# Layer-norm statistics on VectorE: paired-column bn_stats, a shorter variance chain, and the step schedule reordered around them

A Trainium2 kernel in raw Bass, reviewed for correctness before it was run.

## The reference

~~~python
import numpy as np
import jax
import jax.numpy as jnp
def _softmax(x, axis=-1):
    return jax.nn.softmax(x, axis=axis)
def _gelu(x):
    return jax.nn.gelu(x, approximate=True)
def _silu(x):
    return jax.nn.silu(x)
def _sigmoid(x):
    return jax.nn.sigmoid(x)
def _layernorm(x, axis=-1, eps=1e-05):
    m = jnp.mean(x, axis=axis, keepdims=True)
    v = jnp.var(x, axis=axis, keepdims=True)
    return (x - m) / jnp.sqrt(v + eps)
def _scatter_add(tgt, idx, src, axis=0):
    return tgt.at[idx].add(src)
def _segment_sum(src, seg, n):
    return jax.ops.segment_sum(src, seg, n)
kernel_name = 'mk_metaformer_d1_conv_nchw512_r2_04bee0'
def setup_inputs(seed: int=0):
    np.random.seed(seed)
    _w = jnp.asarray
    def _rec_inputs():
        import jax
        import jax.numpy as jnp
        _gk = jax.random.key(seed)
        x = 1.508e-05 + 1 * jax.random.normal(jax.random.fold_in(_gk, 1), (8, 256, 64, 64), jnp.float32)
        return x
    x = _rec_inputs()
    def _L0_conv_setup():
        import jax, jax.numpy as jnp
        import numpy as np
        CHANNELS = [256, 128, 64, 32]
        key = jax.random.key(seed)
        x = jax.random.normal(key, (8, 256, 64, 64), dtype=jnp.float32)
        return {'x': x, 'ind': 0}
    _L0_conv_all = _L0_conv_setup()
    _L0_conv_in = {k: v for k, v in _L0_conv_all.items() if k in ()}
    del _L0_conv_all
    def _L0_ffn_setup():
        import jax, jax.numpy as jnp
        import numpy as np
        MARK_AX, OP_ADD, OP_SUB = (0, 1, 2)
        ALU_LO, ALU_HI = (16, 32)
        AX_CARRY_LO, AX_CARRY_HI = (48, 32)
        OPCODE_BASE = 40
        OUTPUT_LO, OUTPUT_HI, CARRY = (64, 72, 80)
        NIB_A, NIB_B, OP_START = (0, 1, 10)
        RESULT, CARRY_OUT = (50, 101)
        GE_POS, GE_DIM = (8, 80)
        OPC_ADD, OPC_SUB = (25, 26)
        B, S, D = (8, 2048, 256)
        def _decode_nibble(x, base):
            return jnp.argmax(x[..., base:base + 16] > 0.5, axis=-1).astype(x.dtype)
        def _pipeline(h, W, b):
            for i in range(3):
                h = jnp.einsum('bspd,od->bspo', h, W[i]) + b[i]
                if i < 2:
                    h = jax.nn.relu(h)
            return h
        key = jax.random.key(seed)
        kx, k1, k2, k3, k4 = jax.random.split(key, 5)
        x_bd = jax.random.uniform(kx, (B, S, D), dtype=jnp.float32)
        Wa = jax.random.normal(k1, (3, GE_DIM, GE_DIM), dtype=jnp.float32) * 0.05
        ba = jax.random.normal(k2, (3, GE_DIM), dtype=jnp.float32) * 0.05
        Ws = jax.random.normal(k3, (3, GE_DIM, GE_DIM), dtype=jnp.float32) * 0.05
        bs = jax.random.normal(k4, (3, GE_DIM), dtype=jnp.float32) * 0.05
        return {'x_bd': x_bd, 'Wa': Wa, 'ba': ba, 'Ws': Ws, 'bs': bs}
    _L0_ffn_all = _L0_ffn_setup()
    _L0_ffn_in = {k: v for k, v in _L0_ffn_all.items() if k in ('Wa', 'ba', 'Ws', 'bs')}
    del _L0_ffn_all
    return {'x': x, 'L0_ffn_Wa': _L0_ffn_in['Wa'], 'L0_ffn_ba': _L0_ffn_in['ba'], 'L0_ffn_Ws': _L0_ffn_in['Ws'], 'L0_ffn_bs': _L0_ffn_in['bs']}
def reference(x, L0_ffn_Wa, L0_ffn_ba, L0_ffn_Ws, L0_ffn_bs):
    import jax
    import jax.numpy as jnp
    def _L0_conv_ref(x, ind):
        import jax, jax.numpy as jnp
        import numpy as np
        CHANNELS = [256, 128, 64, 32]
        C = CHANNELS[ind]
        assert x.shape[1] == C
        kernel = jnp.full((C, 1, 3, 3), 1.0 / 9.0, dtype=x.dtype)
        out = jax.lax.conv_general_dilated(x, kernel, window_strides=(1, 1), padding=((1, 1), (1, 1)), feature_group_count=C, dimension_numbers=('NCHW', 'OIHW', 'NCHW'))
        return out
    def _L0_ffn_ref(x_bd, Wa, ba, Ws, bs):
        import jax, jax.numpy as jnp
        import numpy as np
        MARK_AX, OP_ADD, OP_SUB = (0, 1, 2)
        ALU_LO, ALU_HI = (16, 32)
        AX_CARRY_LO, AX_CARRY_HI = (48, 32)
        OPCODE_BASE = 40
        OUTPUT_LO, OUTPUT_HI, CARRY = (64, 72, 80)
        NIB_A, NIB_B, OP_START = (0, 1, 10)
        RESULT, CARRY_OUT = (50, 101)
        GE_POS, GE_DIM = (8, 80)
        OPC_ADD, OPC_SUB = (25, 26)
        B, S, D = (8, 2048, 256)
        def _decode_nibble(x, base):
            return jnp.argmax(x[..., base:base + 16] > 0.5, axis=-1).astype(x.dtype)
        def _pipeline(h, W, b):
            for i in range(3):
                h = jnp.einsum('bspd,od->bspo', h, W[i]) + b[i]
                if i < 2:
                    h = jax.nn.relu(h)
            return h
        x = x_bd
        Bsz, seq, _ = x.shape
        x_ge = jnp.zeros((Bsz, seq, GE_POS, GE_DIM), dtype=x.dtype)
        x_ge = x_ge.at[..., 0, NIB_A].set(_decode_nibble(x, ALU_LO))
        x_ge = x_ge.at[..., 1, NIB_A].set(_decode_nibble(x, ALU_HI))
        x_ge = x_ge.at[..., 0, NIB_B].set(_decode_nibble(x, AX_CARRY_LO))
        x_ge = x_ge.at[..., 1, NIB_B].set(_decode_nibble(x, AX_CARRY_HI))
        x_ge = x_ge.at[..., :, OP_START + OPC_ADD].set(x[..., OPCODE_BASE + OPC_ADD][..., None])
        x_ge = x_ge.at[..., :, OP_START + OPC_SUB].set(x[..., OPCODE_BASE + OPC_SUB][..., None])
        mark = x[..., MARK_AX] > 0.5
        m_add = mark & (x[..., OP_ADD] > 0.5)
        m_sub = mark & ~(x[..., OP_ADD] > 0.5) & (x[..., OP_SUB] > 0.5)
        active = (m_add | m_sub).astype(x.dtype)
        y_add = _pipeline(x_ge, Wa, ba)
        y_sub = _pipeline(x_ge, Ws, bs)
        y = jnp.where(m_add[..., None, None], y_add, jnp.where(m_sub[..., None, None], y_sub, x_ge))
        res_lo = jnp.clip(jnp.round(y[..., 0, RESULT]), 0, 15).astype(jnp.int32)
        res_hi = jnp.clip(jnp.round(y[..., 1, RESULT]), 0, 15).astype(jnp.int32)
        oh_lo = jax.nn.one_hot(res_lo, 16, dtype=x.dtype) * active[..., None]
        oh_hi = jax.nn.one_hot(res_hi, 16, dtype=x.dtype) * active[..., None]
        carry = (jnp.round(y[..., 1, CARRY_OUT]) > 0.5).astype(x.dtype) * active
        out = x
        out = out.at[..., OUTPUT_LO:OUTPUT_LO + 16].add(2.0 * oh_lo)
        out = out.at[..., OUTPUT_HI:OUTPUT_HI + 16].add(2.0 * oh_hi)
        out = out.at[..., CARRY].add(carry)
        return out
    def _gn(v, G=32, eps=1e-05):
        B_, C_, H_, W_ = v.shape
        g = v.reshape(B_, G, C_ // G, H_, W_)
        m = jnp.mean(g, axis=(2, 3, 4), keepdims=True)
        s = jnp.var(g, axis=(2, 3, 4), keepdims=True)
        return ((g - m) / jnp.sqrt(s + eps)).reshape(v.shape)
    def _ln_c(v, eps=1e-06):
        m = jnp.mean(v, axis=1, keepdims=True)
        s = jnp.var(v, axis=1, keepdims=True)
        return (v - m) / jnp.sqrt(s + eps)
    def _ln_t(v, eps=1e-05):
        m = jnp.mean(v, axis=-1, keepdims=True)
        s = jnp.var(v, axis=-1, keepdims=True)
        return (v - m) / jnp.sqrt(s + eps)
    def _to_tokens(v):
        B_, C_, H_, W_ = v.shape
        return v.reshape(B_, C_, H_ * W_).transpose(0, 2, 1)
    def _from_tokens(t, like):
        B_, C_, H_, W_ = like.shape
        return t.transpose(0, 2, 1).reshape(B_, C_, H_, W_)
    x = x + _L0_conv_ref(_ln_c(x), 0)
    t = _to_tokens(x)
    t = t + _L0_ffn_ref(_ln_t(t), L0_ffn_Wa, L0_ffn_ba, L0_ffn_Ws, L0_ffn_bs)
    x = _from_tokens(t, x)
    return x
_drawn_inputs = setup_inputs
def setup_inputs(seed=0):
    import zlib
    import numpy as np
    out = dict(_drawn_inputs(seed))
    spreads = {}
    factors = {}
    for name, (base, spread) in spreads.items():
        noise = np.random.default_rng([zlib.crc32(name.encode()), seed]).standard_normal(out[name].shape)
        drawn = base * np.exp(spread * noise) if base else spread * noise
        out[name] = jnp.asarray(drawn.astype(out[name].dtype))
    for name, factor in factors.items():
        out[name] = (out[name] * factor).astype(out[name].dtype)
    return out
~~~

## The kernel before

This version passed the check below.

~~~python
from contextlib import ExitStack
import concourse.bass as bass
from concourse import mybir
F32 = mybir.dt.float32
F32R = mybir.dt.float32r
F16 = mybir.dt.float16
BF16 = mybir.dt.bfloat16
ALU = mybir.AluOpType
ACT = mybir.ActivationFunctionType
B, C, H, W = 8, 256, 64, 64
P = 128
D = 80
IMGS = P // H
PAIRS = B // IMGS
CW = 8
CHUNKS = W // CW
NCHUNK = PAIRS * CHUNKS
HALF = CW // 2
RING = 16
GROUPS = CW // 2
QC = 4
LATE = 1
EARLY = [q for q in range(QC) if q != LATE]
FIRST_PARTS = (0, W // 4, W // 2)
LAST_PARTS = (0, W // 4, W // 2, 3 * W // 4, W)
ALU_LO, ALU_HI, AX_LO, OP_COL, OUT_LO, OUT_HI, CARRY = 16, 32, 48, 65, 64, 72, 80
NIB = 16
UC = OP_COL + 2
OP_ADD_F = 35
RESULT = 50
CARRY_F = D - 1
MAIN = P - D
REM = D - MAIN
NV = 11
V_LO, V_HI, V_ONE = 6, 8, 10
PARTS = 3
ROWS = 2 * PARTS * NV
SCALE = 2048.0
MAGIC = 1.5 * 2.0 ** 23
K_ID, K_BAND, K_RANK, K_IOTA, K_ISA, K_ISS, K_T80, K_T81, K_EPS = 0, 128, 256, 304, 320, 321, 322, 323, 324
K_N = K_EPS + 2 * CW
B_CONV, B_L1M, B_L1R, B_L2, B_FT, B_Y, B_YT = 0, 2, 3, 4, 5, 6, 7
LAST_STEP = NCHUNK + 6
class Chain:
    def __init__(self, eng, sem, per):
        self.eng, self.sem, self.per, self.n = eng, sem, per, 0
    def turn(self, i, n=0):
        self.base, self.n = i * self.per, n
    def count(self, ins):
        ins.then_inc(self.sem, 1)
        self.n += 1
    def wait(self):
        wait(self.eng, self.sem, self.base + self.n)
    def end(self):
        assert self.n == self.per, (self.n, self.per)
def known(i):
    return isinstance(i, int)
def wait(eng, sem, value):
    if not known(value) or value > 0:
        eng.wait_ge(sem, value)
def chunk_at(t, j, pair, lag):
    c = t - lag
    if known(c) and not 0 <= c < NCHUNK:
        return None
    behind = 1 if lag > j else 0
    return c, (j - lag) % CHUNKS, (pair + behind) % 2
def tile_at(t, j, s, lag):
    behind = (lag - s + GROUPS - 1) // GROUPS
    c = t - 4 - behind
    if known(c) and not 0 <= c < NCHUNK:
        return None
    s = (s - lag) % GROUPS
    return GROUPS * c + s, s, c, (j - 4 - behind) % CHUNKS
def run_steps(eng, step):
    for t in range(CHUNKS):
        step(t, t, 0)
    with eng.Fori(1, PAIRS) as pair:
        for j in range(CHUNKS):
            with eng.register(f"pair_{eng.engine.name}_{j}") as copy:
                eng.reg_mov(copy, pair)
                here = eng.snap(copy, min_val=1, max_val=PAIRS - 1)
                step(here * CHUNKS + j, j, here)
    for t in range(NCHUNK, LAST_STEP):
        step(t, t % CHUNKS, t // CHUNKS)
def build(nc, x_d, wa_d, ba_d, ws_d, bs_d, cst_d, out_d):
    with ExitStack() as ctx:
        def sb(name, shape, dt):
            return ctx.enter_context(nc.sbuf_tensor(name, shape, dt))
        def sem(name):
            return ctx.enter_context(nc.semaphore(name))
        xbuf = sb("xbuf", [P, 2 * C * W], F32)
        n32 = sb("n32", [P, 2, HALF, C], F32)
        nhi = sb("nhi", [P, RING, C], F16)
        nlo = sb("nlo", [P, RING, C], F16)
        cst = sb("consts", [P, K_N], F32)
        band = sb("band", [P, P], F16)
        identb = sb("identb", [P, P], BF16)
        stat = sb("stat", [P, 2 * CW, 6], F32)
        s_sum = sb("s_sum", [P, 2 * CW], F32)
        s_dif = sb("s_dif", [P, 2 * CW], F32)
        s_m2 = sb("s_m2", [P, 2 * CW], F32)
        s_dd = sb("s_dd", [P, 2 * CW], F32)
        s_var = sb("s_var", [P, 2, 2 * CW], F32)
        s_sqrt = sb("s_sqrt", [P, 2, 2 * CW], F32)
        s_r0 = sb("s_r0", [P, 2 * CW], F32)
        s_nt = sb("s_nt", [P, 2 * CW], F32)
        s_nu = sb("s_nu", [P, 2 * CW], F32)
        mean = sb("mean", [P, 4, 2 * CW], F32)
        rstd = sb("rstd", [P, 4, 2 * CW], F32)
        rn = sb("rn", [P, 4, CW], F32)
        gain = sb("gain", [P, 4, CW], F32)
        shift = sb("shift", [P, 4, CW], F32)
        ut = sb("ut", [P, CW, UC], F32)
        u = sb("u", [P, CW, UC], F32)
        g = sb("g", [P, CW, 3 * NIB], F32)
        gw = sb("gw", [P, CW, 3, NIB], F32)
        mx1 = sb("mx1", [P, CW, 3], F32)
        nfree = sb("nfree", [P, CW, 3], F32)
        nhit = sb("nhit", [P, CW, 3], F32)
        marks = sb("marks", [P, CW, 3], F32)
        noadd = sb("noadd", [P, CW], F32)
        subraw = sb("subraw", [P, CW], F32)
        xres = sb("xres", [P, CW, 2], F32)
        msk = sb("msk", [P, 4, 3, CW], F32)
        val = sb("val", [P, CW, NV], BF16)
        feat = sb("feat", [P, 2, CW, P], BF16)
        featT = sb("featT", [P, 2, 2, 4 * P], BF16)
        h1m = sb("h1m", [P, 2, 512], F32)
        h1r = sb("h1r", [P, 2, 512], F32R)
        h2 = sb("h2", [P, 2 * GROUPS, 512], F32)
        ysb = sb("ysb", [P, 512], F32)
        ya = sb("ya", [P, CW, 2, 2], F32)
        ys = sb("ys", [P, CW, 2, 2], F32)
        yy = sb("yy", [P, CW, 2, 2], F32)
        yc = sb("yc", [P, CW, 2], F32)
        yr = sb("yr", [P, CW, 2], F32)
        yrr = sb("yrr", [P, CW, 2], F32)
        ycar = sb("ycar", [P, CW], F32)
        ycar2 = sb("ycar2", [P, CW], F32)
        hot = sb("hot", [P, CW, 2, NIB], F32)
        raw = h2[:, :, :].rearrange("p b n -> p (b n)")
        nat = raw[:, 0:2 * D].rearrange("p (k d) -> p k d", k=2)
        nat2, nat2r, nat3 = (raw[:, (2 + k) * P:(3 + k) * P] for k in range(3))
        tl = raw[:, 5 * P:5 * P + 5 * P // 2].bitcast(BF16) \
            .rearrange("p (k n) -> p k n", k=5)
        natb = sb("natb", [P, 2], F32)
        b2 = sb("b2", [P, 2], F32)
        base, res, res2 = (raw[:, k * P:k * P + 3 * NV].rearrange("p (k v) -> p k v", k=3) for k in (8, 9, 10))
        part = sb("part", [P, 3, PARTS, NV], BF16)
        w1 = sb("w1", [P, 5, P], BF16)
        w2m = sb("w2m", [P, P], F32)
        w2r = sb("w2r", [P, P], F32R)
        w3 = sb("w3", [P, 32], F32)
        ps = ctx.enter_context(nc.psum_tensor("ps", [P, 8, 512], F32))
        ftp = ps[:, B_FT, :].bitcast(BF16)
        ytv = ps[:, B_YT, :].rearrange("p (b m o) -> p b m o", b=CW, m=2)
        cst_loaded = sem("cst_loaded")
        w_loaded = sem("w_loaded")
        zeroed = sem("zeroed")
        band_ready = sem("band_ready")
        setup_v = sem("setup_v")
        setup_pe = sem("setup_pe")
        first_loaded = [sem(f"first_loaded{i}") for i in range(len(FIRST_PARTS) - 1)]
        x_loaded = sem("x_loaded")
        stored = [sem(f"stored{q}") for q in range(QC)]
        last_stored = sem("last_stored")
        ln = sem("ln")
        var_ready = sem("var_ready")
        sqrt_ready = sem("sqrt_ready")
        fin_ready = sem("fin_ready")
        n_ready = sem("n_ready")
        hi_ready = sem("hi_ready")
        lo_ready = sem("lo_ready")
        conv_done = sem("conv_done")
        x1_done = sem("x1_done")
        u_read = sem("u_read")
        dec = sem("dec")
        rank_ready = sem("rank_ready")
        top_ready = sem("top_ready")
        feat_ready = sem("feat_ready")
        ft_done = sem("ft_done")
        ft_copied = sem("ft_copied")
        l1m_done = sem("l1m_done")
        l1r_done = sem("l1r_done")
        h1m_ready = sem("h1m_ready")
        h1hi_ready = sem("h1hi_ready")
        h1lo_ready = sem("h1lo_ready")
        l2_done = sem("l2_done")
        h2_ready = sem("h2_ready")
        l3_done = sem("l3_done")
        y_copied = sem("y_copied")
        yt_done = sem("yt_done")
        y_read = sem("y_read")
        out_ready = sem("out_ready")
        hotc = sem("hotc")
        def xview(parity):
            lo = parity * (C * W)
            return xbuf[:, bass.ds(lo, C * W)].rearrange("p (c w) -> p w c", w=W)
        def over(ap, shape):
            return ap.broadcast_to(shape)
        block = ctx.enter_context(nc.Block())
        @block.sync
        def _(sp):
            def tile_part(parity, img, q):
                n = C // QC * W
                return xbuf[img * H:(img + 1) * H, bass.ds(parity * (C * W) + q * n, n)] \
                    .rearrange("p (c w) -> p c w", w=W)
            def dram_part(ap, pair, img, q):
                cs = slice(q * (C // QC), (q + 1) * (C // QC))
                return ap[bass.ds(pair * IMGS + img, 1), cs].rearrange("b c h w -> (b h) c w")
            def load(pair, parity, q):
                for img in range(IMGS):
                    sp.dma_start(tile_part(parity, img, q), dram_part(x_d, pair, img, q)).then_inc(x_loaded, 16)
            def store(pair, q):
                for img in range(IMGS):
                    sp.dma_start(dram_part(out_d, pair, img, q), tile_part(pair % 2, img, q)) \
                        .then_inc(stored[q], 16)
            def columns(parity, img, c0, c1, w0, w1):
                return xbuf[img * H:(img + 1) * H, bass.ds(parity * (C * W) + c0 * W, (c1 - c0) * W)] \
                    .rearrange("p (c w) -> p c w", w=W)[:, :, w0:w1]
            def image(ap, b, c0, c1, w0, w1):
                return ap[b:b + 1, c0:c1, :, w0:w1].rearrange("b c h w -> (b h) c w")
            def load_weights():
                sp.wait_ge(zeroed, 1)
                loads = [
                    (nat[0:D, 0, :], wa_d[0]), (nat[D:P, 0, :], ws_d[0, 0:MAIN]),
                    (nat2[0:D, 0:D], wa_d[1]), (nat2[0:D, D:P], ws_d[1, :, 0:MAIN]),
                    (natb[0:D, 0:1], ba_d[0].unsqueeze(1)), (natb[D:P, 0:1], bs_d[0, 0:MAIN].unsqueeze(1)),
                    (b2[0:D, 0:1], ba_d[1].unsqueeze(1)), (b2[0:D, 1:2], bs_d[1].unsqueeze(1)),
                ]
                for q in range(4):
                    rows = slice(REM * q, REM * (q + 1))
                    loads += [(nat[rows, 1, :], ws_d[0, MAIN:D]), (nat2r[0:D, rows], ws_d[1, :, MAIN:D]),
                              (natb[rows, 1:2], bs_d[0, MAIN:D].unsqueeze(1))]
                for i, (w_d, b_d, f) in enumerate(((wa_d, ba_d, RESULT), (wa_d, ba_d, CARRY_F),
                                                   (ws_d, bs_d, RESULT), (ws_d, bs_d, CARRY_F))):
                    at = D + i // 2
                    loads += [(nat3[i:i + 1, 0:D], w_d[2, f:f + 1]), (nat3[i:i + 1, at:at + 1], b_d[2:3, f:f + 1])]
                assert len(loads) == W_DMAS
                for dst, src in loads:
                    sp.dma_start(dst, src).then_inc(w_loaded, 16)
            per_pair = 16 * IMGS * QC
            sp.dma_start(cst[:, :], cst_d).then_inc(cst_loaded, 16)
            for i, (w0, w1) in enumerate(zip(FIRST_PARTS, FIRST_PARTS[1:])):
                for img in range(IMGS):
                    sp.dma_start(columns(0, img, 0, C, w0, w1), image(x_d, img, 0, C, w0, w1)) \
                        .then_inc(first_loaded[i], 16)
                if i == 0:
                    load_weights()
            for q in range(QC):
                for img in range(IMGS):
                    part = q * C // QC, (q + 1) * C // QC, FIRST_PARTS[-1], W
                    sp.dma_start(columns(0, img, *part), image(x_d, img, *part)).then_inc(x_loaded, 16)
            sp.wait_ge(x_loaded, per_pair)
            for q in range(QC):
                load(1, 1, q)
            def leave(pair):
                sp.wait_ge(out_ready, (pair + 1) * CHUNKS)
                for q in EARLY:
                    store(pair, q)
            def leave_late(pair):
                sp.wait_ge(hotc, (pair + 1) * (CHUNKS * HOT_STEPS))
                store(pair, LATE)
            def enter(pair, q):
                sp.wait_ge(stored[q], 16 * IMGS * (pair + 1))
                load(pair + 2, pair % 2, q)
            with sp.Fori(0, PAIRS - 2) as pair:
                sp.wait_ge(x_loaded, per_pair * (pair + 2))
                leave(pair)
                for q in EARLY:
                    enter(pair, q)
                leave_late(pair)
                enter(pair, LATE)
            leave(PAIRS - 2)
            leave_late(PAIRS - 2)
            pair, left = PAIRS - 1, 0
            late = (LATE * C // QC, (LATE + 1) * C // QC)
            for w0, w1 in zip(LAST_PARTS, LAST_PARTS[1:]):
                chunks = pair * CHUNKS + w1 // CW
                for c0, c1 in ((0, late[0]), (late[1], C), late):
                    if (c0, c1) != late:
                        sp.wait_ge(out_ready, chunks)
                    else:
                        sp.wait_ge(hotc, chunks * HOT_STEPS)
                    for img in range(IMGS):
                        b = pair * IMGS + img
                        sp.dma_start(image(out_d, b, c0, c1, w0, w1),
                                     columns(pair % 2, img, c0, c1, w0, w1)).then_inc(last_stored, 16)
                        left += 16
            for q in range(QC):
                sp.wait_ge(stored[q], 16 * IMGS * (PAIRS - 1))
            sp.wait_ge(last_stored, left)
        @block.vector
        def _(v):
            v.memset(nat2[:, :], 0.0)
            v.memset(nat2r[:, :], 0.0)
            v.memset(nat3[:, :], 0.0)
            v.memset(b2[:, :], 0.0)
            v.memset(base[:, :, :], 0.0).then_inc(zeroed, 1)
            v.memset(tl[:, :, :], 0.0)
            v.memset(feat[:, :, :, :], 0.0)
            v.memset(stat[:, :, :], 0.0)
            v.memset(val[:, :, V_ONE:V_ONE + 1], 1.0).then_inc(zeroed, 1)
            n_setup = [0]
            def done(ins):
                n_setup[0] += 1
                ins.then_inc(setup_v, 1)
                v.wait_ge(setup_v, n_setup[0])
            v.wait_ge(zeroed, 2)
            v.wait_ge(cst_loaded, 16)
            v.tensor_copy(identb[:, :], cst[:, K_ID:K_ID + P])
            v.tensor_copy(band[:, :], cst[:, K_BAND:K_BAND + P]).then_inc(band_ready, 1)
            def setup_parts():
                v.wait_ge(w_loaded, W_DMAS * 16)
                for k in range(2):
                    for j in range(PARTS):
                        v.tensor_copy(base[:, k, 2 * j:2 * j + 2], nat[:, k, OP_ADD_F:OP_ADD_F + 2])
                    for at in (V_LO, V_HI):
                        v.tensor_copy(base[:, k, at:at + 2], nat[:, k, 0:2])
                    v.tensor_copy(base[:, k, V_ONE:V_ONE + 1], natb[:, k:k + 1])
                done(v.tensor_copy(base[:, 2, 0:2], b2[:, :]))
                done(v.tensor_copy(part[:, :, 0, :], base[:, :, :]))
                done(v.tensor_tensor(res[:, :, :], base[:, :, :], part[:, :, 0, :], ALU.subtract))
                done(v.tensor_copy(part[:, :, 1, :], res[:, :, :]))
                done(v.tensor_tensor(res2[:, :, :], res[:, :, :], part[:, :, 1, :], ALU.subtract))
                done(v.tensor_copy(part[:, :, 2, :], res2[:, :, :]))
                flat = part[:, :, :, :].rearrange("p k j v -> p k (j v)")
                half = PARTS * NV
                for pos in range(2):
                    v.tensor_scalar(tl[:, pos, 0:half], flat[:, 0, :], cst[:, K_ISA:K_ISA + 1], None, ALU.mult)
                    v.tensor_scalar(tl[:, pos, half:2 * half], flat[:, 0, :], cst[:, K_ISS:K_ISS + 1], None, ALU.mult)
                    v.tensor_copy(tl[:, 2 + pos, half:2 * half], flat[:, 1, :])
                for m in range(2):
                    for j in range(PARTS):
                        at = (m * PARTS + j) * NV + V_ONE
                        if j == 0:
                            one = K_T80 if m == 0 else K_T81
                            ins = v.tensor_tensor(tl[:, 4, at:at + 1], part[:, 2, j, m:m + 1], cst[:, one:one + 1],
                                                  ALU.add)
                        else:
                            ins = v.tensor_copy(tl[:, 4, at:at + 1], part[:, 2, j, m:m + 1])
                done(ins)
                for k in range(4):
                    at = V_HI if k % 2 == 0 else V_LO
                    rows = tl[:, k, 0:ROWS].rearrange("p (r v) -> p r v", v=NV)
                    ins = v.memset(rows[:, :, at:at + 2], 0.0)
                done(ins)
            def setup_weights():
                v.wait_ge(setup_pe, 1)
                v.tensor_copy(w1[:, :, :], ftp[:, 0:5 * P].rearrange("p (k n) -> p k n", k=5))
                wt = ps[:, B_YT, :].rearrange("p (k n) -> p k n", k=4)
                v.tensor_copy(w2m[:, :], wt[:, 0, :])
                v.tensor_copy(w3[:, :], wt[:, 2, 0:32])
                done(v.tensor_copy(w2r[:, :], wt[:, 1, :]))
                for q in (1, 3):
                    rows = slice(32 * q, 32 * q + 32)
                    ins = v.tensor_tensor(w2r[rows, :], wt[rows, 1, :], w2r[rows, :], ALU.subtract)
                done(ins)
                assert n_setup[0] == SETUP_V
            lnc = Chain(v, ln, LN_STEPS)
            hc = Chain(v, hotc, HOT_STEPS)
            four = [P, CW, 2, 2]
            hot_shape = [P, CW, 2, NIB]
            def variance(i, t, j):
                lnc.wait()
                if i == 0:
                    wait(v, out_ready, t - 5)
                    v.tensor_tensor(s_sum[:, :], stat[:, :, 1], stat[:, :, 4], ALU.add)
                    v.tensor_tensor(s_dif[:, :], stat[:, :, 1], stat[:, :, 4], ALU.subtract)
                    lnc.count(v.tensor_tensor(s_m2[:, :], stat[:, :, 2], stat[:, :, 5], ALU.add))
                elif i == 1:
                    v.tensor_scalar(mean[:, j % 4, :], s_sum[:, :], 0.5, None, ALU.mult)
                    v.scalar_tensor_tensor(s_dd[:, :], s_dif[:, :], 0.25, s_dif[:, :], ALU.mult, ALU.mult)
                    lnc.count(v.scalar_tensor_tensor(s_m2[:, :], s_m2[:, :], 1.0 / C,
                                                     cst[:, K_EPS:K_EPS + 2 * CW], ALU.mult, ALU.add))
                else:
                    lnc.count(v.tensor_tensor(s_var[:, j % 2, :], s_m2[:, :], s_dd[:, :], ALU.add))
            def sigma(i, t, j):
                k, b = (j - 1) % 4, (j - 1) % 2
                if i == 0:
                    lnc.turn(t - 1, AGG_STEPS)
                    v.wait_ge(sqrt_ready, t)
                    lnc.count(v.reciprocal(s_r0[:, :], s_sqrt[:, b, :]))
                    return
                lnc.wait()
                if i == 1:
                    lnc.count(v.scalar_tensor_tensor(s_nt[:, :], s_r0[:, :], -0.5, s_r0[:, :], ALU.mult, ALU.mult))
                elif i == 2:
                    lnc.count(v.tensor_tensor(s_nu[:, :], s_nt[:, :], s_var[:, b, :], ALU.mult))
                elif i == 3:
                    lnc.count(v.scalar_tensor_tensor(rstd[:, k, :], s_nu[:, :], 1.5, s_r0[:, :], ALU.add, ALU.mult))
                    lnc.end()
                else:
                    v.tensor_scalar(rn[:, k, :], rstd[:, k, 0:CW], SCALE / 9.0, None, ALU.mult)
                    v.tensor_scalar(gain[:, k, :], rstd[:, k, CW:], 1.0, None, ALU.add)
                    v.scalar_tensor_tensor(shift[:, k, :], mean[:, k, CW:], -1.0, rstd[:, k, CW:],
                                           ALU.mult, ALU.mult).then_inc(fin_ready, 1)
            def result(i, last, k):
                c, jc, par = last
                cols = xview(par)[:, jc * CW:(jc + 1) * CW, :]
                add, sub, act = (msk[:, k, n, :] for n in range(3))
                if i == 0:
                    hc.turn(c)
                    hc.wait()
                    v.wait_ge(feat_ready, c + 1)
                    v.wait_ge(yt_done, c + 1)
                    v.tensor_tensor(ya[:, :, :, :], ytv[:, :, :, 0:2],
                                    over(add.unsqueeze(2).unsqueeze(3), four), ALU.mult)
                    v.tensor_tensor(ys[:, :, :, :], ytv[:, :, :, 2:4],
                                    over(sub.unsqueeze(2).unsqueeze(3), four), ALU.mult).then_inc(y_read, 1)
                    return
                if i == 1:
                    v.wait_ge(y_read, c + 1)
                    hc.count(v.tensor_tensor(yy[:, :, :, :], ya[:, :, :, :], ys[:, :, :, :], ALU.add))
                    return
                hc.wait()
                if i == 2:
                    v.tensor_scalar(ycar[:, :], yy[:, :, 1, 1], 0.5, None, ALU.is_gt)
                    hc.count(v.tensor_scalar(yc[:, :, :], yy[:, :, :, 0], 0.0, float(NIB - 1), ALU.max, ALU.min))
                elif i == 3:
                    v.tensor_tensor(ycar2[:, :], ycar[:, :], act, ALU.mult)
                    hc.count(v.tensor_scalar(yr[:, :, :], yc[:, :, :], MAGIC, MAGIC, ALU.add, ALU.subtract))
                elif i == 4:
                    hc.count(v.scalar_tensor_tensor(yrr[:, :, :], yr[:, :, :], 1.0,
                                                    over(act.unsqueeze(2), [P, CW, 2]), ALU.add, ALU.mult))
                elif i == 5:
                    hc.count(v.tensor_tensor(hot[:, :, :, :],
                                             over(cst[:, K_IOTA:K_IOTA + NIB].unsqueeze(1).unsqueeze(2), hot_shape),
                                             over(yrr[:, :, :].unsqueeze(3), hot_shape), ALU.is_equal))
                elif i in (6, 7):
                    at = OUT_LO if i == 6 else OUT_HI
                    v.wait_ge(out_ready, c + 1)
                    hc.count(v.scalar_tensor_tensor(cols[:, :, at:at + NIB], hot[:, :, i - 6, :], 2.0,
                                                    cols[:, :, at:at + NIB], ALU.mult, ALU.add))
                else:
                    hc.count(v.tensor_tensor(cols[:, :, CARRY], cols[:, :, CARRY], ycar2[:, :], ALU.add))
                    hc.end()
            def step(t, j, pair):
                first = chunk_at(t, j, pair, 0)
                norm = chunk_at(t, j, pair, 1)
                conv = chunk_at(t, j, pair, 2)
                tok = chunk_at(t, j, pair, 3)
                last = chunk_at(t, j, pair, 6)
                ends = not known(t) or t <= NCHUNK + 1
                begins = not known(t) or 1 <= t <= NCHUNK + 2
                def finish(i):
                    if begins:
                        sigma(i, t, j)
                def put(i):
                    if last:
                        result(i, last, (j - 6) % 4)
                def normalise(w):
                    if norm:
                        c, jc, par = norm
                        if w == 0:
                            v.wait_ge(fin_ready, t)
                        if w % HALF == 0:
                            wait(v, lo_ready, 2 * c + w // HALF - 1)
                        k = (j - 1) % 4
                        ins = v.tensor_scalar(n32[:, w // HALF, w % HALF, :], xview(par)[:, jc * CW + w, :],
                                              mean[:, k, w:w + 1], rn[:, k, w:w + 1], ALU.subtract, ALU.mult)
                        if w % HALF == HALF - 1:
                            ins.then_inc(n_ready, 1)
                def x_statistics(i):
                    if first:
                        c, jc, par = first
                        return v.bn_stats(stat[:, i, :], xview(par)[:, jc * CW + i, :])
                def x1_statistics(i):
                    if conv:
                        c, jc, par = conv
                        return v.bn_stats(stat[:, CW + i, :], xview(par)[:, jc * CW + i, :])
                def add_convolution(s):
                    if conv:
                        c, jc, par = conv
                        w = jc * CW + 2 * s
                        pair_cols = xview(par)[:, w:w + 2, :]
                        v.wait_ge(conv_done, 4 * c + s + 1)
                        v.tensor_tensor(pair_cols, ps[:, B_CONV + s % 2, :].rearrange("p (w c) -> p w c", w=2),
                                        pair_cols, ALU.add).then_inc(x1_done, 1)
                def low_parts(s):
                    if conv and s > 0:
                        v.wait_ge(x1_done, 4 * conv[0] + s)
                    tile = tile_at(t, j, s, 2)
                    if tile:
                        tau, i = tile[:2]
                        low = h1r[64:, i % 2, :]
                        v.wait_ge(h1hi_ready, tau + 1)
                        v.scalar_tensor_tensor(low, ps[64:, B_L1R, :], 0.0, low,
                                               ALU.max, ALU.subtract).then_inc(h1lo_ready, 1)
                if known(t) and t == 3:
                    setup_parts()
                if known(t) and t == 4:
                    setup_weights()
                low_parts(0)
                finish(0)
                if known(t) and t * CW in FIRST_PARTS[:-1]:
                    v.wait_ge(first_loaded[FIRST_PARTS.index(t * CW)], 16 * IMGS)
                elif first and (t * CW == FIRST_PARTS[-1] if known(t) else j == 0):
                    v.wait_ge(x_loaded, (pair + 1) * 16 * IMGS * QC)
                add_convolution(0)
                finish(1)
                x_statistics(0)
                finish(2)
                finish(3)
                x_statistics(1)
                finish(4)
                for w in range(HALF):
                    normalise(w)
                low_parts(1)
                x1_statistics(0)
                x1_statistics(1)
                add_convolution(1)
                x_statistics(2)
                x_statistics(3)
                for w in range(HALF, CW):
                    put(w - HALF)
                    normalise(w)
                low_parts(2)
                x1_statistics(2)
                add_convolution(2)
                x_statistics(4)
                x1_statistics(3)
                put(4)
                x_statistics(5)
                if tok:
                    v.wait_ge(rank_ready, tok[0] + 1)
                    v.tensor_reduce(mx1[:, :, :], gw[:, :, :, :], mybir.AxisListType.X,
                                    ALU.max).then_inc(top_ready, 1)
                low_parts(3)
                x1_statistics(4)
                add_convolution(3)
                x_statistics(6)
                x1_statistics(5)
                counted = x_statistics(7)
                if conv:
                    v.wait_ge(x1_done, 4 * conv[0] + 4)
                put(5)
                x1_statistics(6)
                counted = x1_statistics(7) or counted
                if ends:
                    lnc.turn(t)
                    lnc.count(counted)
                for i in range(3):
                    if ends:
                        variance(i, t, j)
                    put(6 + i)
            run_steps(v, step)
        @block.gpsimd
        def _(pool):
            dc = Chain(pool, dec, DEC_STEPS)
            def step(t, j, pair):
                norm = chunk_at(t, j, pair, 1)
                tok = chunk_at(t, j, pair, 3)
                k4 = (j - 3) % 4
                def low_parts(h):
                    c, jc, par = norm
                    at = (jc * CW + h * HALF) % RING
                    pool.wait_ge(hi_ready, 2 * c + h + 1)
                    pool.tensor_tensor(nlo[:, at:at + HALF, :], n32[:, h, :, :], nhi[:, at:at + HALF, :],
                                       ALU.subtract).then_inc(lo_ready, 1)
                if tok:
                    c, jc, par = tok
                    dc.turn(c)
                    dc.wait()
                    pool.wait_ge(fin_ready, t)
                    shape = [P, CW, UC]
                    dc.count(pool.tensor_tensor(ut[:, :, :], xview(par)[:, jc * CW:(jc + 1) * CW, 0:UC],
                                               over(mean[:, (j - 1) % 4, CW:].unsqueeze(2), shape), ALU.subtract))
                    dc.wait()
                    pool.tensor_tensor(u[:, :, :], ut[:, :, :],
                                       over(rstd[:, (j - 1) % 4, CW:].unsqueeze(2), shape),
                                       ALU.mult).then_inc(u_read, 1)
                    pool.wait_ge(u_read, c + 1)
                    wait(pool, hotc, (c - 3) * HOT_STEPS)
                if norm:
                    low_parts(0)
                if tok:
                    if known(c) and c == 0:
                        pool.wait_ge(zeroed, 2)
                        pool.wait_ge(cst_loaded, 16)
                    add, sub, act = (msk[:, k4, i, :] for i in range(3))
                    pool.tensor_scalar(g[:, :, :], u[:, :, ALU_LO:ALU_LO + 3 * NIB], 0.5, None, ALU.is_gt)
                    pool.tensor_scalar(marks[:, :, :], u[:, :, 0:3], 0.5, None, ALU.is_gt)
                    dc.count(pool.tensor_copy(val[:, :, 0:2], u[:, :, OP_COL:OP_COL + 2]))
                    dc.wait()
                    rank = cst[:, K_RANK:K_RANK + 3 * NIB]
                    pool.tensor_tensor(gw[:, :, :, :].rearrange("p b k n -> p b (k n)"), g[:, :, :],
                                       over(rank.unsqueeze(1), [P, CW, 3 * NIB]), ALU.mult).then_inc(rank_ready, 1)
                    pool.tensor_tensor(add, marks[:, :, 0], marks[:, :, 1], ALU.mult)
                    pool.tensor_tensor(subraw[:, :], marks[:, :, 0], marks[:, :, 2], ALU.mult)
                    pool.tensor_scalar(noadd[:, :], marks[:, :, 1], -1.0, 1.0, ALU.mult, ALU.add)
                    dc.count(pool.tensor_tensor(xres[:, :, :], u[:, :, OP_COL:OP_COL + 2], val[:, :, 0:2],
                                               ALU.subtract))
                    dc.wait()
                    pool.tensor_tensor(sub, subraw[:, :], noadd[:, :], ALU.mult)
                    dc.count(pool.tensor_copy(val[:, :, 2:4], xres[:, :, :]))
                    dc.wait()
                    pool.tensor_tensor(act, add, sub, ALU.add)
                    dc.count(pool.tensor_tensor(val[:, :, 4:6], xres[:, :, :], val[:, :, 2:4], ALU.subtract))
                if norm:
                    low_parts(1)
                if tok:
                    c = tok[0]
                    pool.wait_ge(top_ready, c + 1)
                    pool.tensor_tensor(nfree[:, :, :], over(rank[:, 0:1].unsqueeze(1), [P, CW, 3]), mx1[:, :, :],
                                       ALU.subtract)
                    dc.count(pool.tensor_scalar(nhit[:, :, :], mx1[:, :, :], 0.5, None, ALU.is_gt))
                    dc.wait()
                    pool.tensor_tensor(val[:, :, V_LO:V_LO + 2], nfree[:, :, 0:3:2], nhit[:, :, 0:3:2], ALU.mult)
                    dc.count(pool.tensor_tensor(val[:, :, V_HI:V_HI + 2],
                                               over(nfree[:, :, 1:2], [P, CW, 2]),
                                               over(nhit[:, :, 1:2], [P, CW, 2]), ALU.mult))
                    dc.wait()
                    wait(pool, ft_done, c - 1)
                    half = PARTS * NV
                    shape = [P, CW, PARTS, NV]
                    for m, mask in enumerate((add, sub)):
                        ins = pool.tensor_tensor(
                            feat[:, (j + 1) % 2, :, m * half:(m + 1) * half].rearrange("p b (j v) -> p b j v", v=NV),
                            over(val[:, :, :].unsqueeze(2), shape), over(mask.unsqueeze(2).unsqueeze(3), shape),
                            ALU.mult)
                    ins.then_inc(feat_ready, 1)
                    dc.end()
                    pool.wait_ge(feat_ready, c + 1)
            run_steps(pool, step)
        @block.scalar
        def _(act):
            def step(t, j, pair):
                norm = chunk_at(t, j, pair, 1)
                tok = chunk_at(t, j, pair, 3)
                ffn = chunk_at(t, j, pair, 4)
                back = chunk_at(t, j, pair, 5)
                for s in range(GROUPS):
                    tile = tile_at(t, j, s, 1)
                    if tile:
                        tau = tile[0]
                        act.wait_ge(l1r_done, tau + 1)
                        wait(act, l2_done, tau - 1)
                        act.activation(h1r[:, tile[1] % 2, :], ps[:, B_L1R, :], ACT.Relu).then_inc(h1hi_ready, 1)
                        act.wait_ge(l1m_done, tau + 1)
                        act.activation(h1m[:, tile[1] % 2, :], ps[:, B_L1M, :], ACT.Relu).then_inc(h1m_ready, 1)
                    if s == 0 and ffn:
                        c, jc, par = ffn
                        act.wait_ge(ft_done, c + 1)
                        wait(act, l2_done, 4 * c - 4)
                        act.activation(featT[:, jc % 2, :, :].rearrange("p a n -> p (a n)"), ftp,
                                       ACT.Copy).then_inc(ft_copied, 1)
                    if norm and s < 2:
                        c, jc, par = norm
                        at = (jc * CW + s * HALF) % RING
                        act.wait_ge(n_ready, 2 * c + s + 1)
                        wait(act, conv_done, 2 * (2 * c + s) - 5)
                        act.activation(nhi[:, at:at + HALF, :], n32[:, s, :, :], ACT.Copy).then_inc(hi_ready, 1)
                    tile = tile_at(t, j, s, 2)
                    if tile:
                        tau, i, c, jc = tile
                        act.wait_ge(l2_done, tau + 1)
                        wait(act, l3_done, c - 1)
                        act.activation(h2[:, GROUPS * (jc % 2) + i, :], ps[:, B_L2, :],
                                       ACT.Relu).then_inc(h2_ready, 1)
                    if s == 3 and back:
                        c = back[0]
                        act.wait_ge(l3_done, c + 1)
                        wait(act, yt_done, c)
                        act.activation(ysb[:, :], ps[:, B_Y, :], ACT.Copy).then_inc(y_copied, 1)
                    if tok:
                        c, jc, par = tok
                        if s == 0:
                            act.wait_ge(u_read, c + 1)
                        k = (j - 1) % 4
                        for w in (2 * s, 2 * s + 1):
                            col = xview(par)[:, jc * CW + w, :]
                            ins = act.activation(col, col, ACT.Identity, bias=shift[:, k, w:w + 1],
                                                 scale=gain[:, k, w:w + 1])
                        if s == 3:
                            ins.then_inc(out_ready, 1)
                if not known(t) or t <= NCHUNK + 1:
                    act.wait_ge(ln, LN_STEPS * t + AGG_STEPS)
                    act.activation(s_sqrt[:, j % 2, :], s_var[:, j % 2, :], ACT.Sqrt).then_inc(sqrt_ready, 1)
            run_steps(act, step)
        @block.tensor
        def _(pe):
            pe.wait_ge(band_ready, 1)
            ident = cst[:, K_ID:K_ID + P]
            def setup_weights():
                pe.wait_ge(setup_v, SETUP_V - 2)
                for k in range(5):
                    pe.transpose(ftp[:, k * P:(k + 1) * P], tl[:, k, :], identb[:, :])
                for k, src in enumerate((nat2, nat2r, nat3)):
                    ins = pe.transpose(ps[:, B_YT, k * P:(k + 1) * P], src[:, :], ident)
                ins.then_inc(setup_pe, 1)
            def convolve(conv, s):
                c, jc, par = conv
                w = jc * CW + 2 * s
                bank = ps[:, B_CONV + s % 2, :].rearrange("p (w c) -> p w c", w=2)
                pieces = []
                for d in (0, -1, 1):
                    if 0 <= w + d and w + d + 2 <= W and (w + d) % RING != RING - 1:
                        pieces.append((0, 2, (w + d) % RING))
                    else:
                        pieces += [(i, 1, (w + d + i) % RING) for i in range(2) if 0 <= w + d + i < W]
                wait(pe, x1_done, 4 * c + s - 1)
                if s in (0, 1, 3):
                    pe.wait_ge(lo_ready, 2 * c + (1 if s == 0 else 2 if s == 1 or jc == CHUNKS - 1 else 3))
                n = 0
                for src in (nhi, nlo):
                    for i, k, at in pieces:
                        n += 1
                        ins = pe.matmul(bank[:, i:i + k, :], band[:, :], src[:, at:at + k, :],
                                        start=n == 1, stop=n == 2 * len(pieces))
                ins.then_inc(conv_done, 1)
            def step(t, j, pair):
                conv = chunk_at(t, j, pair, 2)
                ffn = chunk_at(t, j, pair, 4)
                back = chunk_at(t, j, pair, 5)
                last = chunk_at(t, j, pair, 6)
                if known(t) and t == 3:
                    setup_weights()
                if known(t) and t == 4:
                    pe.wait_ge(setup_v, SETUP_V)
                for s in range(GROUPS):
                    if conv:
                        convolve(conv, s)
                    if s == 0 and ffn:
                        c, jc, par = ffn
                        pe.wait_ge(feat_ready, c + 1)
                        wait(pe, ft_copied, c)
                        for b in range(CW):
                            at = (b % 2) * 4 * P + b // 2 * P
                            ins = pe.transpose(ftp[:, at:at + P], feat[:, jc % 2, b, :], identb[:, :])
                        ins.then_inc(ft_done, 1)
                    tile = tile_at(t, j, s, 1)
                    if tile:
                        tau, i, c, jc = tile
                        if i == 0:
                            pe.wait_ge(ft_copied, c + 1)
                        rhs = featT[:, jc % 2, i // 2, :]
                        wait(pe, h1lo_ready, tau)
                        pe.matmul(ps[:, B_L1R, :], w1[:, 2 + i % 2, :], rhs, start=True,
                                  stop=True).then_inc(l1r_done, 1)
                        wait(pe, h1m_ready, tau)
                        pe.matmul(ps[:, B_L1M, :], w1[:, i % 2, :], rhs, start=True, stop=True).then_inc(l1m_done, 1)
                    tile = tile_at(t, j, s, 2)
                    if tile:
                        tau, i, c, jc = tile
                        pe.wait_ge(h1m_ready, tau + 1)
                        wait(pe, h2_ready, tau)
                        pe.matmul(ps[:, B_L2, :], w1[:, 4, :], featT[:, jc % 2, i // 2, :], start=True, stop=False)
                        pe.matmul(ps[:, B_L2, :], w2m[:, :], h1m[:, i % 2, :], start=False, stop=False)
                        pe.wait_ge(h1lo_ready, tau + 1)
                        pe.matmul(ps[:, B_L2, :], w2r[:, :], h1r[:, i % 2, :], start=False,
                                  stop=True).then_inc(l2_done, 1)
                    if s == 2 and back:
                        c, jc, par = back
                        wait(pe, y_copied, c)
                        pe.wait_ge(h2_ready, 4 * c + 4)
                        for i in range(GROUPS):
                            ins = pe.matmul(ps[32 * i:32 * i + 32, B_Y, :], w3[:, :],
                                            h2[:, GROUPS * (jc % 2) + i, :], start=True, stop=True)
                        ins.then_inc(l3_done, 1)
                    if s == 0 and last:
                        c = last[0]
                        pe.wait_ge(y_copied, c + 1)
                        wait(pe, y_read, c)
                        for q in range(4):
                            ins = pe.transpose(ps[:, B_YT, q * P:(q + 1) * P], ysb[:, q * P:(q + 1) * P], ident)
                        ins.then_inc(yt_done, 1)
            run_steps(pe, step)
W_DMAS = 8 + 12 + 8
SETUP_V = 10
AGG_STEPS, LN_STEPS = 4, 8
HOT_STEPS = 8
DEC_STEPS = 7
def constants():
    import numpy as np
    k = np.zeros((P, K_N), np.float32)
    k[:, K_ID:K_ID + P] = np.eye(P)
    rows = np.arange(P)
    near = (np.abs(rows[:, None] - rows[None, :]) <= 1) & (rows[:, None] // H == rows[None, :] // H)
    k[:, K_BAND:K_BAND + P] = near / SCALE
    k[:, K_RANK:K_RANK + 3 * NIB] = np.tile(NIB - np.arange(NIB), 3)
    k[:, K_IOTA:K_IOTA + NIB] = np.arange(NIB) + 1
    k[:, K_ISA] = rows < D
    k[:, K_ISS] = rows >= D
    k[:, K_T80] = rows == D
    k[:, K_T81] = rows == D + 1
    k[:, K_EPS:K_EPS + CW] = 1e-6
    k[:, K_EPS + CW:] = 1e-5
    return k
def kernel(x, L0_ffn_Wa, L0_ffn_ba, L0_ffn_Ws, L0_ffn_bs):
    import numpy as np
    import concourse.bacc as bacc
    from concourse.bass_utils import run_bass_kernel_spmd
    nc = bacc.Bacc("TRN2", target_bir_lowering=False, num_devices=1)
    arrays = {"x": x, "wa": L0_ffn_Wa, "ba": L0_ffn_ba, "ws": L0_ffn_Ws, "bs": L0_ffn_bs, "cst": constants()}
    arrays = {k: np.ascontiguousarray(a) for k, a in arrays.items()}
    aps = [nc.dram_tensor(k, a.shape, mybir.dt.from_np(a.dtype), kind="ExternalInput").ap()
           for k, a in arrays.items()]
    out = nc.dram_tensor("out", (B, C, H, W), F32, kind="ExternalOutput").ap()
    build(nc, *aps, out)
    r = run_bass_kernel_spmd(nc, [arrays], core_ids=[0])
    return r.results[0]["out"]
~~~

## The change

The kernel takes per-token mean and variance with `bn_stats`, which returns two groups of count, mean and sum of squared deviations. The new version streams two neighbouring columns interleaved, so that each group holds the whole statistics of one token. This halves the number of `bn_stats` instructions and removes the step that merged the two half-statistics. `variance` shrinks to one fused operation and a copy of the mean, the `ln` chain goes from eight steps to six, and the remaining work is spread again over the step.

~~~diff
--- before.py
+++ after.py
@@ -94,13 +94,9 @@
         nlo = sb("nlo", [P, RING, C], F16)
         cst = sb("consts", [P, K_N], F32)
         band = sb("band", [P, P], F16)
         identb = sb("identb", [P, P], BF16)
-        stat = sb("stat", [P, 2 * CW, 6], F32)
-        s_sum = sb("s_sum", [P, 2 * CW], F32)
-        s_dif = sb("s_dif", [P, 2 * CW], F32)
-        s_m2 = sb("s_m2", [P, 2 * CW], F32)
-        s_dd = sb("s_dd", [P, 2 * CW], F32)
+        stat = sb("stat", [P, 2 * CW, 3], F32)
         s_var = sb("s_var", [P, 2, 2 * CW], F32)
         s_sqrt = sb("s_sqrt", [P, 2, 2 * CW], F32)
         s_r0 = sb("s_r0", [P, 2 * CW], F32)
         s_nt = sb("s_nt", [P, 2 * CW], F32)
@@ -360,22 +356,14 @@
             lnc = Chain(v, ln, LN_STEPS)
             hc = Chain(v, hotc, HOT_STEPS)
             four = [P, CW, 2, 2]
             hot_shape = [P, CW, 2, NIB]
-            def variance(i, t, j):
+            def variance(t, j):
                 lnc.wait()
-                if i == 0:
-                    wait(v, out_ready, t - 5)
-                    v.tensor_tensor(s_sum[:, :], stat[:, :, 1], stat[:, :, 4], ALU.add)
-                    v.tensor_tensor(s_dif[:, :], stat[:, :, 1], stat[:, :, 4], ALU.subtract)
-                    lnc.count(v.tensor_tensor(s_m2[:, :], stat[:, :, 2], stat[:, :, 5], ALU.add))
-                elif i == 1:
-                    v.tensor_scalar(mean[:, j % 4, :], s_sum[:, :], 0.5, None, ALU.mult)
-                    v.scalar_tensor_tensor(s_dd[:, :], s_dif[:, :], 0.25, s_dif[:, :], ALU.mult, ALU.mult)
-                    lnc.count(v.scalar_tensor_tensor(s_m2[:, :], s_m2[:, :], 1.0 / C,
-                                                     cst[:, K_EPS:K_EPS + 2 * CW], ALU.mult, ALU.add))
-                else:
-                    lnc.count(v.tensor_tensor(s_var[:, j % 2, :], s_m2[:, :], s_dd[:, :], ALU.add))
+                wait(v, out_ready, t - 5)
+                lnc.count(v.scalar_tensor_tensor(s_var[:, j % 2, :], stat[:, :, 2], 1.0 / C,
+                                                 cst[:, K_EPS:K_EPS + 2 * CW], ALU.mult, ALU.add))
+                v.tensor_copy(mean[:, j % 4, :], stat[:, :, 1])
             def sigma(i, t, j):
                 k, b = (j - 1) % 4, (j - 1) % 2
                 if i == 0:
                     lnc.turn(t - 1, AGG_STEPS)
@@ -460,16 +448,19 @@
                         ins = v.tensor_scalar(n32[:, w // HALF, w % HALF, :], xview(par)[:, jc * CW + w, :],
                                               mean[:, k, w:w + 1], rn[:, k, w:w + 1], ALU.subtract, ALU.mult)
                         if w % HALF == HALF - 1:
                             ins.then_inc(n_ready, 1)
-                def x_statistics(i):
+                def statistics(chunk, at, s):
+                    c, jc, par = chunk
+                    w = jc * CW + 2 * s
+                    return v.bn_stats(stat[:, at + 2 * s:at + 2 * s + 2, :].rearrange("p w n -> p (w n)"),
+                                      xview(par)[:, w:w + 2, :].rearrange("p w c -> p c w"))
+                def x_statistics(s):
                     if first:
-                        c, jc, par = first
-                        return v.bn_stats(stat[:, i, :], xview(par)[:, jc * CW + i, :])
-                def x1_statistics(i):
+                        return statistics(first, 0, s)
+                def x1_statistics(s):
                     if conv:
-                        c, jc, par = conv
-                        return v.bn_stats(stat[:, CW + i, :], xview(par)[:, jc * CW + i, :])
+                        return statistics(conv, CW, s)
                 def add_convolution(s):
                     if conv:
                         c, jc, par = conv
                         w = jc * CW + 2 * s
@@ -500,51 +491,44 @@
                 add_convolution(0)
                 finish(1)
                 x_statistics(0)
                 finish(2)
+                x_statistics(1)
                 finish(3)
-                x_statistics(1)
                 finish(4)
                 for w in range(HALF):
                     normalise(w)
                 low_parts(1)
                 x1_statistics(0)
-                x1_statistics(1)
                 add_convolution(1)
-                x_statistics(2)
-                x_statistics(3)
                 for w in range(HALF, CW):
                     put(w - HALF)
                     normalise(w)
                 low_parts(2)
-                x1_statistics(2)
+                x1_statistics(1)
+                put(4)
                 add_convolution(2)
-                x_statistics(4)
-                x1_statistics(3)
-                put(4)
-                x_statistics(5)
+                x_statistics(2)
                 if tok:
                     v.wait_ge(rank_ready, tok[0] + 1)
                     v.tensor_reduce(mx1[:, :, :], gw[:, :, :, :], mybir.AxisListType.X,
                                     ALU.max).then_inc(top_ready, 1)
                 low_parts(3)
-                x1_statistics(4)
+                x1_statistics(2)
+                put(5)
                 add_convolution(3)
-                x_statistics(6)
-                x1_statistics(5)
-                counted = x_statistics(7)
+                put(6)
+                counted = x_statistics(3)
                 if conv:
                     v.wait_ge(x1_done, 4 * conv[0] + 4)
-                put(5)
-                x1_statistics(6)
-                counted = x1_statistics(7) or counted
+                put(7)
+                counted = x1_statistics(3) or counted
                 if ends:
                     lnc.turn(t)
                     lnc.count(counted)
-                for i in range(3):
-                    if ends:
-                        variance(i, t, j)
-                    put(6 + i)
+                put(8)
+                if ends:
+                    variance(t, j)
             run_steps(v, step)
         @block.gpsimd
         def _(pool):
             dc = Chain(pool, dec, DEC_STEPS)
@@ -767,9 +751,9 @@
                         ins.then_inc(yt_done, 1)
             run_steps(pe, step)
 W_DMAS = 8 + 12 + 8
 SETUP_V = 10
-AGG_STEPS, LN_STEPS = 4, 8
+AGG_STEPS, LN_STEPS = 2, 6
 HOT_STEPS = 8
 DEC_STEPS = 7
 def constants():
     import numpy as np
~~~

## The check

The check is the build for the chip, then a run in the instruction-level simulator with its race detector on. The run must end, and the outputs must be finite and agree with the reference within bounds. The ways it can end:

A. it passes
B. a data race: two accesses to the same memory (SBUF, PSUM or DRAM) that nothing orders, a PSUM bank conflict among them
C. a semaphore race: a wait that different increments can meet, or an increment or clear that is not ordered with a wait and can change what the wait sees
D. deadlock or hang: instructions wait on each other for ever, whether the build finds the cycle, the simulator stops, or the run times out
E. NaN or inf turns up in an output or on the way
F. wrong values: finite, but they differ from the reference by more than the check allows
G. a read of memory that was never written or still holds another tile's data, or an access out of bounds
H. the build refuses the kernel: no space, an operand or instruction that the hardware rules do not allow, or a check of the builder such as low-precision accumulation
I. the chip stops the program with an error

## The review, before the run

**bn_stats operands (least trusted).** The input is `xview(par)[:, w:w + 2, :].rearrange("p w c -> p c w")`, shape [128, 256, 2] with steps 64 and 1. The stream is therefore c0w0, c0w1, c1w0, and so on, 512 elements.
- If the two groups are the alternate elements, group 0 is column w and group 1 is column w+1.
- The old code merged the groups symmetrically, so it does not prove an alternate split over a first-half/second-half split. A half split would give wrong values.
- The old input was [128, 256], so a three-dimensional input and a length of 512 are both new here. No line in the file shows a limit that either one breaks.
- The access stays inside each partition's row, which suits the Trainium skill's SBUF page: partitions come from dim 0 and later dims are element steps.

**Output layout.** `stat` is [P, 16, 3], and `stat[:, at+2s:at+2s+2, :]` flattens to six contiguous floats. Index 1 is the mean and index 2 is M2 for each token. The old formula `(M2a+M2b)/C + 0.25*dif²` shows that index 2 is count times variance. With count 256, `stat[:, :, 2] * (1/C) + eps` is the right variance, and the eps columns match the x and x1 halves. The pairs s=0..3 cover all eight columns in each half.

**`ln` counts.**
- Step t counts the last `bn_stats` (6t+1) and `s_var` (6t+2).
- Step t+1 counts the reciprocal, `s_nt`, `s_nu` and `rstd`, reaching 6t+6.
- `AGG_STEPS, LN_STEPS = 2, 6` agrees, and `lnc.end()` sees 6.
- ScalarE waits for 6t+2, exactly the `s_var` write. The next increment needs `sqrt_ready`, so no other increment can meet that wait early.
- The factor 6 on a register expression is no new risk, since `DEC_STEPS = 7` already multiplies one.
- In the tail, `counted` comes from `x1_statistics(3)` at t = NCHUNK and NCHUNK+1. At t = 0 and 1 it comes from `x_statistics(3)`.

**The uncounted `tensor_copy(mean...)`.** It follows the counted `s_var` write.
- The next counted instruction is the reciprocal. `finish(1)` waits for it before `x_statistics(0)` overwrites `stat`, which closes the write-after-read.
- VectorE reads of `mean` come after the `ln` waits. GpSimd's read comes after `fin_ready`.
- Reuse of the four-slot `mean` is guarded by `wait(v, out_ready, t - 5)`, still ahead of the write. It proves that GpSimd's read for chunk t-6 is over, through `u_read`.
- The VectorE page's warning about same-engine read-after-write is met: `lnc.wait()` stands between `bn_stats` and both readers.

**`s_var` reuse.** Slot t%2 was read by ScalarE at t-2, ordered by `sqrt_ready`, and by `s_nu` at t-1, ordered by `ln`.

**x1 ordering.** `x1_statistics(s)` reads columns 2s and 2s+1, written by `add_convolution(s)`. `low_parts(s+1)` waits `x1_done >= 4c+s+1` for s=0..2, and the explicit wait for 4c+4 precedes `x1_statistics(3)`.

**Moved `put` calls.** Their order is still 0 to 8, each except `put(1)` with `hc.wait()`, and the count is 8. `put(6)` now waits `out_ready >= t-5` earlier in the step. ScalarE supplies that in its step t-3, which needs nothing from VectorE's step t, so no cycle appears. The overlapping LO, HI and CARRY updates remain serialised.

**PSUM.** The order of reads from the convolution, B_L1R and B_YT banks against their semaphores has not changed.

**Initialisation.** `stat` is still fully zeroed, so the x1 half at t = 0 and 1 gives mean 0 and variance 1e-5, which is finite. The deleted tiles have no remaining use.

**Numerics.** Only the rounding of mean and variance moves, at fp32 level. A 0.5 threshold could flip for an isolated token, but this is unlikely.

Chances: A 0.87, B 0.02, C 0.01, D 0.01, E 0.01, F 0.03, G 0.01, H 0.04, I 0.00.

Forecast: A

## The result

The version passed the check.

## An earlier try

An earlier version of this change deadlocked:

~~~text
DeadlockException: Deadlock detected!
simulate(): machine quiescent with 62 timeline(s) still parked — deadlock:
  core 0 I-3284: parked on SemWait { wait: SyncWait { sync_type: semaphore, id: 119, ant_name: Some("hi_ready"), wait_mode: sem_ge_imm, wait_value: Some(1), wait_reg: None }, receive_overhead_ns: 35 }
  core 0 I-3286: parked on DeviceAcquire { device: Engine { engine: Pool, component: WAIT_STAGE }, role: OTHER, parts: DeviceParts { mask: 65535, mode: 0 } }
  core 0 I-3288: parked on DeviceAcquire { device: Engine { engine: Pool, component: WAIT_STAGE }, role: OTHER, parts: DeviceParts { mask: 65535, mode: 0 } }
  core 0 I-3290: parked on DeviceAcquire { device: Engine { engine: Pool, component: WAIT_STAGE }, role: OTHER, parts: DeviceParts { mask: 65535, mode: 0 } }
  core 0 I-3292: parked on DeviceAcquire { device: Engine { engine: Pool, component: WAIT_STAGE }, role: OTHER, parts: DeviceParts { mask: 65535, mode: 0 } }
  core 0 I-3294: parked on DeviceAcquire { device: Engine { engine: Pool, component: WAIT_STAGE }, role: OTHER, parts: DeviceParts { mask: 65535, mode: 0 } }
[cut]
~~~

From that version to this one:

~~~diff
--- before.py
+++ after.py
@@ -492,15 +492,14 @@
                 finish(1)
                 x_statistics(0)
                 finish(2)
-                for w in range(2):
-                    finish(3 + w)
+                x_statistics(1)
+                finish(3)
+                finish(4)
+                for w in range(HALF):
                     normalise(w)
-                normalise(2)
-                normalise(3)
                 low_parts(1)
                 x1_statistics(0)
                 add_convolution(1)
-                x_statistics(1)
                 for w in range(HALF, CW):
                     put(w - HALF)
                     normalise(w)
~~~

## Which parts matter

Each of these was run through the same check:

- the change without its part at lines 98 to 102 (from `stat = sb("stat", [P, 2 * CW, 6], F32)`) of the kernel before: was refused by the build ("AssertionError: bn_stats output free size must be 6, got 12 /   line 76, in run_steps: step(t, t, 0) /   line 497, in step: x_statistics(0)")
- the change without its part at lines 504 to 505 (from `finish(3)`) of the kernel before: passed the check

## Why

**The build limit on `bn_stats`.** The run that kept `stat` at six floats per column was refused with "bn_stats output free size must be 6, got 12". The builder therefore wants exactly six output elements. The new `stat` is `[P, 2 * CW, 3]`, so `stat[:, at + 2 * s:at + 2 * s + 2, :]` flattens to 2 × 3 = 6. The tile shape and the paired call have to change together.

**The group split.** The stream is `.rearrange("p w c -> p c w")`, which alternates the two columns. `variance` then treats index 1 and index 2 of each group as one token's mean and sum of squared deviations over 256 channels. If the groups were the first and second half of the stream, each would mix two tokens, and LayerNorm would be wrong for both. The version passed the value comparison, so in the simulator the groups are the alternate elements.

**`fin_ready`, where the earlier try failed.** In the earlier code VectorE ran `finish(3)`, then `normalise(0)`, then `finish(4)`.
- The waiter is `v.wait_ge(fin_ready, t)` in `normalise(0)`. The only increment is in `finish(4)`, later in the same in-order program, so VectorE waited for itself.
- At t = 1 `begins` is true for the first time. `fin_ready` is 0 and the wait asks for 1.
- The printed line fits. `low_parts` on GpSimd waits for `hi_ready` at `2 * c + h + 1`, which is 1 only for c = 0 and h = 0, and chunk 0 is normalised at t = 1.
- ScalarE's first `hi_ready` needs `n_ready`, which `normalise(3)` gives, and VectorE never reaches it.

The new order puts `finish(4)` before the whole loop over `normalise`. The log is cut before any VectorE line, so this rests on code order and on the small diff. That diff also moves `x_statistics(1)`, which at t = 1 waits on no semaphore and so cannot block.

**The order of `x_statistics(1)` and `finish(3)`.** The run without the part at lines 504 to 505 passed, so that part is not needed for correctness. `finish(3)` does not touch `stat`. The write-after-read on `stat` is closed earlier: the mean copy and `s_var` precede the reciprocal in VectorE's queue, and `finish(1)` waits for the reciprocal before `x_statistics(0)`.

**The `ln` counts.** Step t raises `ln` to 6t+1 with the last `bn_stats` and to 6t+2 with `s_var`. Step t+1 adds four, up to 6t+6. ScalarE waits for `LN_STEPS * t + AGG_STEPS` = 6t+2, exactly the `s_var` write. With the old constants 4 and 8, `lnc.end()` would still be satisfied, because `turn(t - 1, AGG_STEPS)` starts the count at AGG_STEPS. At t = 0 the semaphore would reach only 2 while ScalarE waited for 4, and VectorE would then wait for `sqrt_ready`: a deadlock (not run).

**Reuse of `mean`.** The slot written at step t last held the x1 statistics of chunk t-6. `wait(v, out_ready, t - 5)` proves that chunk left ScalarE, which had waited for `u_read`, after GpSimd's read of `mean`. In the new order `put(6)`, which stands above `variance`, already waits for `out_ready` at c + 1 with c = t-6, the same value, and the step's `rank_ready` wait also comes after GpSimd's read. The wait in `variance` therefore repeats an ordering that the step already has (no run drops it).

**Not settled.** No run isolates the moved `put` calls or the removed merge. No timing is shown.

## On a chip

The alternate-element split of `bn_stats`, and its acceptance of a 512-element interleaved input, rest on the simulator and builder alone; nothing shown measures either on a chip. The same-engine hazards of the statistics rest on the code's `ln`, `x1_done` and `fin_ready` waits, which meet the warning in the Trainium skill's VectorE page that back-to-back operations do not make a read-after-write safe.

## The review in hindsight

The forecast was right. The deciding steps were the output layout, the count of `ln` to 6t+2 and 6t+6, and the write-after-read on `stat` closed by `finish(1)`. The review also named the group split as the place to trust least, and the pass answered it for the simulator.

One check was left unwritten. The review says "VectorE reads of `mean` come after the `ln` waits" and mentions `fin_ready` only for GpSimd. It never placed `v.wait_ge(fin_ready, t)` in `normalise(0)` against the increment in `finish(4)` on the same engine, although the change moves `x_statistics(1)` in that neighbourhood. The order of `finish(4)` and the `normalise` loop is the same as in the kernel before, so the omission did no harm here. That is where the earlier try deadlocked. Two lines in code order would have closed it: `finish(4)` stands above `for w in range(HALF):`. The deadlock checks that it wrote out concern the `ln` counts and the moved `put` calls.

## What to carry to other kernels

When instructions are reordered inside one engine's program, check every wait whose increment comes from the same engine: the same-engine increments needed to reach the awaited value must come before the wait in program order (an earlier turn of a loop counts), or the engine waits for itself. The first stuck line that a deadlock report prints may sit several engines downstream, so follow the chain back to a waiter with no producer ahead of it. When an instruction's input shape changes, check what output size it needs and how the output tile is sliced: the builder here refused twelve output elements for `bn_stats` and asked for six.
